# A change to a kernel

A Trainium2 kernel in raw Bass. Each change is traced through the code before it is run; then its result is given, and at the end why.

## The inputs

From the reference program:

~~~python
kernel_name = 'mk_flamingo_gated_d2_seqx_r8_46c3a9'
~~~

The reference program's inputs, by name, type and shape:

~~~text
x: float32 [16, 128, 256]
ctx_2048: float32 [16, 128, 256]
mask_Bx1x2048_fk1: float32 [16, 1, 256]
g_xattn: float32 [2]
g_ffn: float32 [2]
L0_xattn_Wq: float32 [128, 128]
L0_xattn_bq: float32 [128]
L0_xattn_Wk: float32 [128, 128]
L0_xattn_bk: float32 [128]
L0_xattn_Wv: float32 [128, 128]
L0_xattn_bv: float32 [128]
L0_ffn_gate_w: float32 [1024, 256]
L0_ffn_gate_b: float32 [1024]
L0_ffn_val_w: float32 [1024, 256]
L0_ffn_val_b: float32 [1024]
L0_ffn_out_w: float32 [256, 1024]
L0_ffn_out_b: float32 [256]
L1_xattn_q_w: float32 [256, 2048]
L1_xattn_q_b: float32 [2048]
L1_xattn_k_w: float32 [256, 2048]
L1_xattn_k_b: float32 [2048]
L1_xattn_v_w: float32 [256, 2048]
L1_xattn_v_b: float32 [2048]
L1_xattn_ki_w: float32 [256, 2048]
L1_xattn_ki_b: float32 [2048]
L1_xattn_vi_w: float32 [256, 2048]
L1_xattn_vi_b: float32 [2048]
L1_xattn_o_w: float32 [2048, 256]
L1_xattn_o_b: float32 [256]
L1_xattn_nq_s: float32 [2048]
L1_xattn_nkt_s: float32 [2048]
L1_xattn_nki_s: float32 [2048]
L1_ffn_positions: int32 [2, 128]
L1_ffn_ln1_w: float32 [256]
L1_ffn_ln2_w: float32 [256]
L1_ffn_q_w: float32 [3072, 256]
L1_ffn_kv_w: float32 [4160, 256]
L1_ffn_o_w: float32 [256, 2048]
L1_ffn_gate_w: float32 [16, 256]
L1_ffn_w1: float32 [16, 352, 256]
L1_ffn_w2: float32 [16, 256, 176]
L1_ffn_sh_gu_w: float32 [704, 256]
L1_ffn_sh_down_w: float32 [256, 352]
~~~

## The kernel

This version passes the check below. Parts that the changes do not touch are left out, as marked.

~~~python
import numpy as np
from contextlib import ExitStack
import concourse.bass as bass
from concourse import mybir
from concourse.bass import ds
F32 = mybir.dt.float32
F32R = mybir.dt.float32r
BF16 = mybir.dt.bfloat16
ALU = mybir.AluOpType
ACT = mybir.ActivationFunctionType
AX = mybir.AxisListType
P = 128
BATCHES, TOKENS, DIM = 16, 128, 256
KT = DIM // P
NEG = 1.0e6
A_HEADS, A_HD = 16, 8
A_SLOTS = 4
A_TILES = A_HEADS // A_SLOTS
A_ROWS = P // A_SLOTS
# ... lines 20 to 24 left out
class Scope:
    def __init__(self, nc, stack, tag, kept=None):
        self.nc, self.stack, self.tag, self.sems = nc, stack, tag, [] if kept is None else kept.sems
        if kept is None:
# ... lines 29 to 37 left out
    def sem(self, name):
        self.sems.append(self.nc.alloc_semaphore(f"{self.tag}_{name}"))
        return self.sems[-1]
# ... lines 41 to 100 left out
        mm = pe.matmul(bank[:, 0:GW], self.weights[n][:, h, P * k:P * k + P], self.weights[n][:, h, :],
                       start=(h == 0), stop=(h == HEADS - 1))
# ... lines 103 to 113 left out
class TernaryStart:
    FIRST = 12
# ... lines 116 to 131 left out
    def place(self, tm_at, dead_at, qs_at, ks_at, vt_at):
# ... lines 133 to 141 left out
        self.braw = put("braw", [3, 2, B_HID], F32, dead_at + 18 * KT * B_HID)
# ... lines 143 to 148 left out
        small.at = tm_at + 4 * n * DIM
# ... lines 150 to 163 left out
    def load(self, sp):
        for k, w in enumerate(("b_gate_w", "b_val_w", "b_out_w")):
            sp.dma_start(self.raw[:, k, :], self.io[w]).then_inc(self.ld_w[k], 16)
        sp.dma_start(self.braw[:, :, :].rearrange("p w n -> p (w n)"), self.io["b_bias"]).then_inc(self.ld_b, 16)
# ... lines 168 to 189 left out
    def negated_bias(self, act, k):
        act.wait_ge(self.coef_ready, k + 1)
        act.activation(self.bneg[:, k, :], self.braw[:, k, :], ACT.Copy, scale=self.bcoef[:, k:k + 1])\
# ... lines 193 to 199 left out
    def send_scale(self, eng, k, sT, sraw, n):
        eng.wait_ge(self.sT_ready, k + 1)
        for row, lo in enumerate((0, 1, 0)):
            eng.dma_start(sraw[row:row + 1, :].rearrange("o (b t) -> o b t", t=P), sT[lo * n:lo * n + n, :])\
# ... lines 204 to 263 left out
    def bias_rows(self, dve, k):
        dve.wait_ge(self.bneg_ready, k + 1)
        dve.wait_ge(self.blank, 4)
        dve.scalar_tensor_tensor(self.brow[0:3, k, :], self.braw[:, k, :], self.rgw[0:3, k:k + 1],
                                 self.bneg[:, k, :].bitcast(F32), ALU.mult, ALU.add).then_inc(self.brow_ready, 1)
# ... lines 269 to 277 left out
def attend_channels(nc, res, io, gate, work, tern):
    x_sb, ident = res["x"], res["ident"]
    with ExitStack() as stack:
# ... lines 281 to 286 left out
        wh = s.sb("wh", [P, 2 * 512 + P], F32R)
        wl = s.sb("wl", [P, 2 * 512 + P], F32R)
        bext = s.sb("bext", [P, 2 * 512 + P], F32R)
        mext = s.sb("mext", [P, BATCHES * DIM], F32R)
# ... lines 291 to 298 left out
        ch = s.sb("ch", [P, 2, DIM], F32R)
        cl = s.sb("cl", [P, 2, DIM], F32R)
# ... lines 301 to 306 left out
        vT = s.sb("vT", [P, A_BUFS, 2, A_HEADS, A_ROWS])
        ecst = s.sb("ecst", [4 * BATCHES, 2])
# ... lines 309 to 314 left out
        var = s.sb("var", [P, BATCHES])
        half = s.sb("half", [P, BATCHES])
        rstd = s.sb("rstd", [P, BATCHES])
        nbias = s.sb("nbias", [P, BATCHES])
        mx = s.sb("mx", [P, 2, 2, A_HEADS])
# ... lines 320 to 326 stand in the diff
        rden = s.sb("rden", [P, DIM])
        add = s.sb("add", [P, DIM])
        tern.place(tm_at, dead_at, qs_at, ks_at, vt_at)
        S1_BANKS = 3
        proj = [s.ps(f"proj{k}", [P, 2, DIM]) for k in range(2)]
        s1 = [s.ps(f"s1_{k}", [P, 2, DIM]) for k in range(S1_BANKS)]
        s2 = [s.ps(f"s2_{k}", [P, 2, DIM]) for k in range(2)]
        out = s.ps("out", [P, 2, DIM])
        ld_w, ld_b, ld_e, ld_g = s.sem("ld_w"), s.sem("ld_b"), s.sem("ld_e"), s.sem("ld_g")
        ld_x, ld_c, ld_m = ([s.sem(f"{n}{k}") for k in range(2)] for n in ("ld_x", "ld_c", "ld_m"))
        w_hi, w_lo, b_hi, b_ext = s.sem("w_hi"), s.sem("w_lo"), s.sem("b_hi"), s.sem("b_ext")
        m_hi, m_parts, m_ext, blank_ext = s.sem("m_hi"), s.sem("m_parts"), s.sem("m_ext"), s.sem("blank_ext")
        ones_set, blank, tg_ready, tgm_ready = (s.sem(n) for n in ("ones_set", "blank", "tg_ready",
                                                                        "tgm_ready"))
        ln_own, var_ready, rstd_ready = s.sem("ln_own"), s.sem("var_ready"), s.sem("rstd_ready")
        nbias_ready, xn_ready = s.sem("nbias_ready"), s.sem("xn_ready")
        xm_ready, xh_ready, xl_ready = s.sem("xm_ready"), s.sem("xh_ready"), s.sem("xl_ready")
        cm_ready, ch_ready, cl_ready = s.sem("cm_ready"), s.sem("ch_ready"), s.sem("cl_ready")
        q_psum, k_psum, v_psum = s.sem("q_psum"), s.sem("k_psum"), s.sem("v_psum")
        q_hi, k_hi, v_ready = s.sem("q_hi"), s.sem("k_hi"), s.sem("v_ready")
# ... lines 347 to 355 left out
        heads = nc.dram_tensor("a_heads", (2, 2, P, DIM), F32, kind="Internal").ap()
        U = A_HEADS
        ALL = BATCHES * U
        FIRST = 4
        SLOTS = range(-U, ALL + 5 * U)
        CLOSING = 33
        def unit1(t):
            return divmod(t, U) if 0 <= t < ALL else None
        def unit2(t):
            return divmod(t - A_LAG, U) if 0 <= t - A_LAG < ALL else None
        def built(t):
            return t // U + 1 if t // U + 1 < BATCHES else None
        def turned(t):
            b = t // U - 1
            return b if t % U == 2 and 0 <= b < BATCHES else None
# ... lines 371 to 374 left out
        gram_bank = {i: b[:, :, :].rearrange("p a n -> p (a n)") for i, b in ((0, out), (2, proj[0]), (3, s1[0]))}
# ... lines 376 to 378 left out
        def weighed(t):
# ... lines 380 to 382 left out
            return (w // U, w % U // A_SLOTS) if 0 <= w < ALL and w % A_SLOTS == A_SLOTS - 1 else None
        def copied(t):
            b, rest = divmod(t - A_LAG - (12 if t > ALL + 6 else 11), U)
            return (b, rest // 8) if rest % 8 == 0 and 0 <= b < BATCHES else None
        def closed(t):
            b = (t - A_LAG - CLOSING) // U
            return b if (t - A_LAG - CLOSING) % U == 0 and 0 <= b < BATCHES else None
# ... lines 390 to 395 stand in the diff
        REST_POW, REST_BIAS = 21, 26
        GRAM_SLOTS = {0: (0, 24), 2: (239, 16)}
        FILLED, MEASURE, AGGREGATED, DEVIATED, NORMAL = 250, (256, 257, 258, 259), 260, 261, 265
        ABSOLUTE, SUMMED, GAUGED = (254, 257, 260), (259, 263, 267), (260, 264, 268)
        SCALED, CLIPPED = (262, 266, 271), (269, 273, 277)
# ... lines 401 to 410 left out
        def bank_of(b, kind, part):
            return (5 * b + ORDER.index(f"{kind}{part}")) % 2
        def freed(eng, b, kind, part):
            k = 5 * b + ORDER.index(f"{kind}{part}") - 2
            if k < 0:
                return
            pb, i = divmod(k, 5)
            if i < 2:
                eng.wait_ge(q_stack, 2 * pb + i + 1)
            elif i < 4:
                eng.wait_ge(k_stack, 2 * pb + i - 1)
            else:
                eng.wait_ge(v_ready, pb + 1)
        def s1_use(b, u):
            return (U + 1) * b + u + (1 if u >= 3 else 0)
# ... lines 426 to 428 left out
        def s1_free(eng, use):
            b, i = divmod(use - S1_BANKS, U + 1)
# ... lines 431 to 434 left out
            else:
                eng.wait_ge(max_ready, min(U * b + (i if i < 3 else i - 1) + 1, ALL))
        def out_bank(b, half):
            return {(BATCHES - 2, 1): proj[0], (BATCHES - 1, 0): proj[1]}.get((b, half), out)
        def send(eng, p, part):
            for r in range(A_SLOTS):
                a = A_ROWS * r + A_HD * part
                eng.dma_start(heads[p, part].rearrange("(r j d) t -> r d j t", r=A_SLOTS, j=A_TILES)[r],
                              osb[a:a + A_HD, p, :, :]).then_inc(sent[p], 16)
        with nc.Block() as block:
            @block.sync
            def _(sp):
                lo, rest = slice(0, FIRST), slice(FIRST, BATCHES)
                sp.dma_start(x_sb[:, lo, :], io["x"][lo].rearrange("b p n -> p b n")).then_inc(ld_x[0], 16)
                sp.dma_start(wraw[:, 0:512], io["a_wq4"]).then_inc(ld_w, 16)
                sp.dma_start(wraw[:, 512:1024], io["a_wk4"]).then_inc(ld_w, 16)
                sp.dma_start(wraw[:, 1024:1152], io["a_wv"]).then_inc(ld_w, 16)
                sp.dma_start(cst[:, :], io["a_consts"]).then_inc(ld_w, 16)
                sp.dma_start(g[:, :], gate.broadcast_to([P, 1])).then_inc(ld_g, 16)
# ... lines 454 to 460 stand in the diff
                sp.dma_start(ctx_sb[:, rest, :], io["ctx"][rest].rearrange("b p n -> p b n")).then_inc(ld_c[1], 16)
                sp.dma_start(tm[:, rest, :].rearrange("p b n -> p (b n)"),
                             io["mask"][:, FIRST * DIM:].broadcast_to([P, (BATCHES - FIRST) * DIM])).then_inc(ld_m[1], 16)
                def maxima(b):
                    sp.wait_ge(mT_ready, b + 1)
                    for r in range(A_SLOTS):
                        row = A_ROWS * r + 27
                        sp.dma_start(qs[row:row + 1, b % A_BUFS, :, :].bitcast(F32),
                                     mT[A_TILES * r:A_TILES * r + A_TILES, b % 2, :].bitcast(F32))\
                            .then_inc(m_in[b % 2], 16)
                def gather(b):
# ... lines 472 to 497 left out
            def _(pool):
                pool.memset(half[:, :], -0.5).then_inc(blank, 1)
                pool.memset(mext[:, :].bitcast(F32), 0.0).then_inc(blank_ext, 1)
                pool.memset(bext[:, :].bitcast(F32), 0.0).then_inc(blank_ext, 1)
# ... lines 502 to 518 left out
                def rest_c(b):
                    pool.wait_ge(cm_ready, b + 1)
                    after(pool, v_psum, b - 1)
                    pool.tensor_copy(ch[:, b % 2, :], cm[:, b % 2, :]).then_inc(ch_ready, 1)
                    pool.wait_ge(ch_ready, b + 1)
                    pool.tensor_tensor(cl[:, b % 2, :], cm[:, b % 2, :], ch[:, b % 2, :].bitcast(F32), ALU.subtract)\
# ... lines 525 to 545 left out
                for t in SLOTS:
                    b = prepared(t)
                    if b is not None and t % U == 2:
                        centre_x(b)
                        centre_c(b)
                    if b is not None and t % U == 8:
# ... lines 552 to 557 left out
                    if closed(t) is not None and closed(t) < BATCHES - 1:
                        close(closed(t))
                    if t == FILLED:
                        pool.wait_ge(tgm_ready, 14)
                        pool.wait_ge(s2_psum, U * 14)
# ... lines 563 to 568 left out
            def _(act):
                lo = slice(0, FIRST)
                act.dma_start(mraw[:, :], io["mask4"]).then_inc(ld_e, 16)
                act.dma_start(ecst[:, :], io["a_econsts"]).then_inc(ld_e, 16)
                act.dma_start(braw[:, :], io["a_bias"]).then_inc(ld_b, 16)
                act.dma_start(tm[:, lo, :].rearrange("p b n -> p (b n)"),
                              io["mask"][:, 0:FIRST * DIM].broadcast_to([P, FIRST * DIM])).then_inc(ld_m[0], 16)
                act.dma_start(ctx_sb[:, lo, :], io["ctx"][lo].rearrange("b p n -> p b n")).then_inc(ld_c[0], 16)
# ... lines 577 to 579 left out
                act.activation(wh[:, :], wraw[:, :], ACT.Copy).then_inc(w_hi, 1)
                act.wait_ge(ld_b, 16)
                act.activation(bhi[:, :], braw[:, :], ACT.Copy).then_inc(b_hi, 1)
                def normal_x(b):
                    act.wait_ge(nbias_ready, 2 if b >= FIRST else 1)
                    after(act, xm_ready, b - 1)
                    act.activation(xn[:, b % 2, :], x_sb[:, b, :], ACT.Identity, scale=rstd[:, b:b + 1],
                                   bias=nbias[:, b:b + 1]).then_inc(xn_ready, 1)
# ... lines 588 to 592 left out
                def round_piece(b, kind, part):
                    psum_s, hi_s, stack_s, k = (q_psum, q_hi, q_stack, 0) if kind == "q" else (k_psum, k_hi, k_stack, 1)
                    act.wait_ge(psum_s, 2 * b + part + 1)
                    if k == 0:
                        after(act, k_stack, 2 * (b - 1) + part + 1)
                    else:
                        act.wait_ge(q_stack, 2 * b + part + 1)
                    act.activation(hi[:, part, :, :], proj[bank_of(b, kind, part)][:, :, :], ACT.Copy).then_inc(hi_s, 1)
                def read_v(b):
# ... lines 602 to 604 left out
                    act.activation(vT[:, b % A_BUFS, :, :, 0:A_HD],
                                   proj[bank_of(b, "v", 0)][:, :, 0:P].rearrange("p t (h d) -> p t h d", h=A_HEADS),
                                   ACT.Copy).then_inc(v_ready, 1)
                def read_maxima(b):
# ... lines 609 to 611 left out
                    use = (U + 1) * (b + 1) + 3
# ... lines 613 to 618 left out
                def exponential(w):
                    if w % A_SLOTS == 0:
                        after(act, out_psum, w // A_SLOTS + 1 - PR // A_SLOTS)
                    if w == 0:
                        act.wait_ge(b_ext, 1)
                    act.wait_ge(s2_psum, w + 1)
                    act.activation(prob[:, w % PR, :, :], s2_bank(w)[:, :, :], ACT.Exp, scale=1.0 / A_ROOT)\
# ... lines 626 to 632 left out
                for t in SLOTS:
                    if unit2(t):
                        exponential(t - A_LAG)
                    u = t % U
                    if turned(t) is not None:
                        read_maxima(turned(t))
                    if built(t) is not None and u in (1, 5, 9, 13):
                        round_piece(built(t), *PIECES[u - 1])
                    if built(t) is not None and u == 14:
                        read_v(built(t))
                    if prepared(t) is not None and u == 0:
                        normal_x(prepared(t))
                    if copied(t) is not None:
# ... lines 646 to 648 left out
                    if gram_made(t) is not None:
# ... lines 650 to 666 left out
                act.wait_ge(moved[p], 32 * i)
                send(act, p, 1)
                act.wait_ge(sent[p], 128 * (i + 1))
                act.wait_ge(x_done, 3 * (BATCHES - 2))
                act.dma_start(den[:, p, :], heads[p, 1]).then_inc(moved[p], 16)
# ... lines 672 to 706 stand in the diff
                    rows = slice(A_ROWS * r, A_ROWS * r + A_ROWS)
                    use = s1_use(b, u)
                    if t == 0:
                        if u % 8 == 0:
                            pe.wait_ge(q_stack, 2 * b + u // 8 + 1)
# ... lines 712 to 716 left out
                    mm = pe.matmul(s1_bank(b, u)[:, t, :], qs[rows, b % A_BUFS, j, P * t:P * t + P],
                                   ks[rows, b % A_BUFS, j, :], start=True, stop=True)
                    if t == 1:
                        mm.then_inc(s1_psum, 1)
                def second(b, v, t):
                    j, r = v // A_SLOTS, (v + 2) % A_SLOTS
                    rows = slice(A_ROWS * r, A_ROWS * r + A_ROWS)
                    w = U * b + v
                    if t == 0:
                        if v == 0:
                            pe.wait_ge(m_in[b % 2], 64 * (b // 2 + 1))
                        if w < len(s2):
                            pe.wait_ge(max_ready, U)
# ... lines 730 to 735 left out
                    mm = pe.matmul(s2_bank(w)[:, t, :], ks[rows, b % A_BUFS, j, P * t:P * t + P],
                                   qs[rows, b % A_BUFS, j, :], start=True, stop=True)
                    if t == 1:
                        mm.then_inc(s2_psum, 1)
                def turn_maxima(b):
                    use = (U + 1) * (b + 1) + 3
                    pe.wait_ge(max_ready, U * (b + 1))
# ... lines 743 to 746 left out
                def weigh(b, j):
                    pe.wait_ge(prob_ready, U * b + A_SLOTS * (j + 1))
# ... lines 749 to 753 left out
                    if j % 2 == 0 and o is proj[0]:
                        pe.wait_ge(work.gram_lo, work.grams_to(2))
                    if j % 2 == 0 and o is not out:
                        pe.wait_ge(k_stack, 2 * BATCHES)
                        pe.wait_ge(v_ready, BATCHES)
                    if j % 2 == 0 and o is out:
                        after(pe, out_copied, 2 * b + j // 2 if b < BATCHES - 1 else 2 * b - 1)
                    for t in range(2):
                        for v in range(A_SLOTS):
                            r = (v + 2) % A_SLOTS
                            mm = pe.matmul(o[A_ROWS * r:A_ROWS * r + A_ROWS, j % 2, :],
                                           vT[:, b % A_BUFS, t, A_TILES * r + j, :],
                                           prob[:, (U * b + A_SLOTS * j + v) % PR, t, :], start=(t == 0), stop=(t == 1),
                                           skip_group_check=True)
# ... lines 768 to 773 left out
                turn_over(pe, out[:, 0, 0:P], ident, WARM)
                for t in SLOTS:
                    one, two = unit1(t), unit2(t)
                    for c in range(2):
                        if one:
# ... lines 779 to 789 stand in the diff
                            project(b, *PIECES[u], 1)
                        if u == 13:
                            project_v(b)
                    if t in SUMMED:
                        pe.wait_ge(mT_ready, BATCHES)
# ... lines 795 to 806 left out
            def _(dve):
# ... lines 808 to 823 left out
                dve.scalar_tensor_tensor(mparts[:, :], mhi[:, :].bitcast(F32), ecst[:, 1:2], mraw[:, :],
# ... lines 825 to 827 left out
                condense(0, FIRST, 0)
                dve.wait_ge(w_hi, 1)
                dve.wait_ge(ld_w, 16 * 4)
                dve.tensor_tensor(wl[:, :], wraw[:, :], wh[:, :].bitcast(F32), ALU.subtract).then_inc(w_lo, 1)
                mean_bias(0, FIRST, 0)
# ... lines 833 to 839 stand in the diff
                def stack_piece(b, kind, part):
                    hi_s, stack_s, k = (q_hi, q_stack, 0) if kind == "q" else (k_hi, k_stack, 1)
                    t = (qs, ks)[k]
                    dve.wait_ge(hi_s, 2 * b + part + 1)
                    after(dve, s2_psum, U * (b - A_BUFS + 1))
                    dve.scalar_tensor_tensor(t[:, b % A_BUFS, 2 * part:2 * part + 2, :], hi[:, part, :, :].bitcast(F32),
                                             cst[:, k:k + 1], proj[bank_of(b, kind, part)][:, :, :],
                                             ALU.mult, ALU.add).then_inc(stack_s, 1)
                def take_max(b, u):
                    dve.wait_ge(s1_psum, U * b + u + 1)
# ... lines 850 to 854 left out
                def invert(b, k):
                    c = slice(P * k, P * k + P)
# ... lines 857 to 869 left out
                for t in SLOTS:
                    if unit1(t):
                        take_max(*unit1(t))
                    u, b = t % U, built(t)
                    if b is not None and u in (2, 6, 10, 14):
                        stack_piece(b, *PIECES[u - 2])
# ... lines 876 to 884 left out
                    if closed(t + 2) is not None:
                        invert(closed(t + 2), 0)
                    if closed(t) is not None:
# ... lines 888 to 890 left out
                    if gram_made(t) is not None:
# ... lines 892 to 911 left out
                    if t == BIASED:
                        tern.bias_rows(dve, 0)
                        tern.bias_rows(dve, 1)
# ... lines 915 to 917 left out
def bit_linear_ffn(nc, res, out_b, blank_rows, work, tern):
# ... lines 919 to 922 left out
    FIRST, REST = tern.FIRST, BATCHES - tern.FIRST
    POOLED = 4
    with ExitStack() as stack:
# ... lines 926 to 976 left out
        with nc.Block() as block:
# ... lines 978 to 1010 left out
            def _(act):
                def rounded_x(n):
# ... lines 1013 to 1015 left out
                    act.activation(xr[:, n % 2, :], xn_of(n), ACT.Identity, scale=sx[:, n:n + 1], bias=back[:, 0:1])\
# ... lines 1017 to 1028 left out
                def rounded_h(n, c):
                    cols = slice(HALF * c, HALF * c + HALF)
                    act.wait_ge(gh_ready, n + 1)
                    after(act, hq_ready, 2 * (n - 1) + c + 1)
                    act.activation(hr[:, cols], h[:, n % 2, cols], ACT.Identity, scale=gh[:, 2:3], bias=back[:, 0:1])\
# ... lines 1034 to 1124 left out
            def _(dve):
# ... lines 1126 to 1140 left out
                def hidden(n, c):
                    cols = slice(HALF * c, HALF * c + HALF)
# ... lines 1143 to 1158 left out
                def quantise_h(n, c):
                    cols = slice(HALF * c, HALF * c + HALF)
# ... lines 1161 to 1197 left out
GT = GB * TOKENS
UNITS = GROUPS * 4
def pair_of(rows, m, n):
    return rows[:, m // 2, n, :, 2 * P * (m % 2):2 * P * (m % 2) + 2 * P]
def prepare_text_free(nc, work, x_sb, ident, xn, ctx_sb, own_T, image_T, rqs, nrqs, ob, g, loads, fetch, first):
    with ExitStack() as stack:
        s = Scope(nc, stack, "r", work.scope)
        FIRST = 4
# ... lines 1206 to 1238 left out
        with nc.Block() as block:
# ... lines 1240 to 1243 left out
            def _(pool):
# ... lines 1245 to 1252 left out
                def low_context(q):
                    pool.wait_ge(c_hi, q + 1)
                    cols = slice(SPAN * q, SPAN * q + SPAN)
# ... lines 1256 to 1295 left out
            def _(act):
                def high_context(q):
                    cols = slice(SPAN * q, SPAN * q + SPAN)
                    act.activation(image_T[:, q, 0, :, :], raw[:, :, cols], ACT.Copy).then_inc(c_hi, 1)
                def normal_x(n):
                    act.wait_ge(nbias_ready, 1 if n < FIRST else 2)
                    act.activation(xn[:, n, 0:DIM], x_sb[:, n, :], ACT.Identity, scale=rstd[:, n:n + 1],
                                   bias=nbias[:, n:n + 1]).then_inc(xn_ready, 1)
# ... lines 1304 to 1350 left out
            def _(pe):
# ... lines 1352 to 1358 left out
                def gram_rows(w, b):
# ... lines 1360 to 1368 left out
                    y, g_, cols = y_ps[n % 4], b // 4, slice(P * (b % 4), P * (b % 4) + P)
# ... lines 1370 to 1490 left out
class EarlyExpertData:
    def __init__(self, nc, gate_w, gu_w, down_w, ln2_w):
# ... lines 1493 to 1504 left out
        self.rows = low("rows", [P, BATCHES, ROW], F32, EXPERTS * 2 * W_COLS)
# ... lines 1506 to 1551 left out
def attend_tokens(nc, x_sb, ident, image_T, own_T, first, work, rqs, nrqs, ln1, before, early):
    QC = 4 * HD
    scale = float(QHD) ** -0.5
    with ExitStack() as stack:
        s = Scope(nc, stack, "ca", work.scope)
        sources = ((own_T, image_T), (own_T, own_T))
        rows = early.rows
# ... lines 1559 to 1565 left out
        prob, pT = (spare[:, 2 * GT * k:2 * GT * k + 2 * GT].rearrange("p (n b t) -> p n b t", n=2, b=GB)
# ... lines 1567 to 1571 left out
        sums = s.sb("sums", [P, 2, GB])
# ... lines 1573 to 1667 left out
        with nc.Block() as block:
            @block.sync
            def _(sp):
                sp.dma_start(wb, ln1.broadcast_to([P, DIM])).then_inc(ld_n, 16)
                def load(layer, i, part):
                    q = i + QUADS * layer
                    if part == "qk":
                        sp.wait_ge(wqk_lo, q * 4)
                        first.load_qk(sp, layer, i)
                    elif part == "v":
# ... lines 1678 to 1683 left out
                def save(g_):
                    sp.wait_ge(x_added, ADDED + g_)
                    b = slice(GB * g_, GB * g_ + GB)
                    sp.dma_start(before[b].rearrange("b p n -> p b n"), x_sb[:, b, :]).then_inc(saved, 16)
                load(0, 0, "o")
                with sp.Fori(1, QUADS) as i:
                    for part in ("qk", "v", "o"):
                        load(0, i, part)
# ... lines 1692 to 1703 left out
                with sp.Fori(1, QUADS) as i:
                    for part in ("qk", "v", "o"):
                        load(1, i, part)
            @block.scalar
            def _(act):
                def split_qk(layer, i, h):
# ... lines 1710 to 1715 left out
                    c = slice(HD * h, HD * h + HD)
# ... lines 1717 to 1731 left out
                def copy_k(t, layer, k):
# ... lines 1733 to 1735 left out
                    if layer == 0:
                        ins = act.activation(o, i_, ACT.Identity, bias=bqk[:, 1, k % 4:k % 4 + 1])
# ... lines 1738 to 1740 left out
                def exponentials(t, layer, k):
                    g_, p = k // 4, k % 2
                    act.wait_ge(nb_ready, t + 1)
                    for b in range(GB):
                        r = GB * g_ + b
                        ins = act.activation(prob[:, p, b, :], prob[:, p, b, :], ACT.Exp, bias=nb[:, p, b:b + 1],
# ... lines 1747 to 1752 left out
                def round_oT(t, layer, k):
                    act.wait_ge(oT_psum, t + 1)
                    after(act, acc_psum, t - 1)
                    if layer == 0:
                        ins = act.activation(oT_h[:, k % 2, :, :], oT_ps[:, :, :], ACT.Identity,
                                             bias=bv[:, k % 4:k % 4 + 1])
# ... lines 1759 to 1761 left out
                def centre(g_):
                    act.wait_ge(nbias_ready, g_ + 1)
                    act.wait_ge(saved, 16 * (g_ + 1))
                    for b in range(GB):
                        n = GB * g_ + b
                        act.activation(x_sb[:, n, :], x_sb[:, n, :], ACT.Identity, scale=rstd[:, b:b + 1],
                                       bias=nbias[:, b:b + 1]).then_inc(ln_ready, 1)
# ... lines 1769 to 1781 left out
                def body(layer, i):
                    for k in range(16):
# ... lines 1784 to 1799 left out
                        if split_o_turn(k) is not None:
# ... lines 1801 to 1817 left out
            def _(pool):
# ... lines 1819 to 1862 left out
                def body(layer, i):
                    for k in range(16):
# ... lines 1865 to 1874 left out
                        pool.tensor_tensor(prob[:, k % 2, :, :], prob[:, k % 2, :, :],
# ... lines 1876 to 1887 left out
            def _(pe):
# ... lines 1889 to 1892 left out
                def project_qk(t, layer, g_, h, k):
# ... lines 1894 to 1897 left out
                    c = slice(HD * h, HD * h + HD)
# ... lines 1899 to 1902 left out
                def project_v(n, layer, g_, b, turns):
# ... lines 1904 to 1906 left out
                    tok = slice(P * b, P * b + P)
# ... lines 1908 to 1920 left out
                def scores(t, k):
# ... lines 1922 to 1925 left out
                    for b in range(GB):
                        tok = slice(P * b, P * b + P)
                        mm = pe.matmul(s_ps[:, b, :], qk[:, p, 0, tok], qk[:, p, 1, tok], start=True, stop=True)
                    mm.then_inc(s_psum, 1)
                def turn_probs(t, k):
                    pe.wait_ge(prob_ready, t + 1)
                    after(pe, pT_ready, t)
                    for b in range(GB):
                        mm = pe.transpose(pT_ps[:, b, :], prob[:, k % 2, b, :], ident[:, :])
                    mm.then_inc(pT_psum, 1)
                def weigh(t, k):
# ... lines 1937 to 1941 left out
                    c = slice(HD * h, HD * h + HD)
# ... lines 1943 to 1950 left out
                def body(layer, i):
                    last = following(layer, i) is None
                    q = i + QUADS * layer
                    for k in range(16):
# ... lines 1955 to 1957 left out
                        turns = 0 if now is None else len([n for n in TURN if n <= now])
                        if end is not None:
# ... lines 1960 to 1964 left out
                        if end in FLIP:
                            turn(PAIRS + FLIP[end], rows, min(v_count(WHOLE - 1, 0, end + 1), UNITS * WHOLE))
# ... lines 1967 to 1985 left out
                def out_turn(q, k):
# ... lines 1987 to 1992 left out
                    for b in range(GB):
                        ah, al, bh, bl = oT_h[:, p, b, :], oT_l[:, p, b, :], wo_h[:, h, :], wo_l[:, h, :]
                        pe.matmul(acc[:, b, :], ah, bh, start=(h == 0 and b % 2 == 0), stop=False, skip_group_check=True)
                        pe.matmul(acc[:, b, :], ah, bl, start=False, stop=False, skip_group_check=True)
                        mm = pe.matmul(acc[:, b, :], al, bh, start=False, stop=(h == 3), skip_group_check=True)
# ... lines 1998 to 2014 left out
            def _(dve):
# ... lines 2016 to 2022 left out
                def scale_k(i, h):
                    if h == 0:
                        dve.wait_ge(ld_qk, first.qk_loaded(0, i))
                    c = slice(HD * h, HD * h + HD)
# ... lines 2027 to 2034 left out
                def split_qk(layer, i, h):
                    dve.wait_ge(wqk_hi, (i + QUADS * layer) * 4 + h + 1)
                    c = slice(HD * h, HD * h + HD)
# ... lines 2038 to 2045 left out
                def split_o(layer, i, h):
                    c = slice(DIM * h, DIM * h + DIM)
# ... lines 2048 to 2068 left out
                def shift(t, layer, k):
# ... lines 2070 to 2073 left out
                    dve.tensor_tensor(prob[:, p, :, :], s_ps[:, :, :], m, ALU.mult if layer == 0 else ALU.add)\
                       .then_inc(s_read, 1)
                    dve.wait_ge(s_read, t + 1)
                    dve.tensor_reduce(mx[:, p, :], prob[:, p, :, :], AX.X, ALU.max).then_inc(mx_ready, 1)
# ... lines 2078 to 2091 left out
                def add_group(q, k):
# ... lines 2093 to 2096 left out
                    b = slice(GB * g_, GB * g_ + GB)
# ... lines 2098 to 2135 left out
                def shrink(g_):
                    dve.wait_ge(ld_n, 32)
                    dve.wait_ge(rstd_ready, GROUPS + g_ + 1)
                    for b in range(GB):
                        n = GB * g_ + b
                        dve.scalar_tensor_tensor(rows[:, n, 0:DIM], x_sb[:, n, :], rstd[:, b:b + 1], early.ln2[:, :],
# ... lines 2142 to 2146 left out
                def body(layer, i):
                    last = following(layer, i) is None
                    q = i + QUADS * layer
                    for k in range(16):
# ... lines 2151 to 2153 left out
                        if layer == 1 and k == 0 and now is not None:
# ... lines 2155 to 2167 left out
                        if split_o_turn(k) is not None:
# ... lines 2169 to 2237 left out
PLANES = 4
# ... lines 2239 to 2242 left out
class ExpertWeights:
    def __init__(self, nc, stack, w, w2, kept):
        s = Scope(nc, stack, "mw", kept)
        self.w, self.w2 = w, w2
        self.rows = s.sb("rows", [P, X_OWN, ROW])
# ... lines 2248 to 2270 left out
        sem = self.ld_e[n % RAW_BUFS] if n < LATE else self.ld_late[n - LATE]
# ... lines 2272 to 2282 left out
    def tile(self, t):
        n = t % X_BUFS
        if n < X_OWN:
            return self.rows[:, n, :]
# ... lines 2287 to 2308 left out
def sort_and_share(nc, stack, x_sb, ident, first, early, consts, gate, slots, filled, kept):
# ... lines 2310 to 2316 left out
    xT, rows, gw = early.x, early.rows, early.gw
# ... lines 2318 to 2404 left out
    def sync(sp):
# ... lines 2406 to 2416 left out
        sp.dma_start(slots[1:1 + BATCHES * TOKENS, :].rearrange("(g p b) c -> p g b c", g=GROUPS, b=GB),
                     rows[:, :, :].rearrange("p (g b) c -> p g b c", b=GB))\
# ... lines 2419 to 2446 left out
    def down(pe, t):
        (g_, j), p = divmod(t, SH_TILES), t % 2
        r = slice(0, width(j))
# ... lines 2450 to 2456 left out
        for b in range(GB):
            ah, al = (a[r, p, P * b:P * b + P] for a in (hid_h, hid_l))
            pe.matmul(acc[:, b, :], ah, d_h[r, j, :], start=(j == 0 and b % 2 == 0), stop=False,
                      skip_group_check=True)
            pe.matmul(acc[:, b, :], ah, d_l[r, j, :], start=False, stop=False, skip_group_check=True)
            mm = pe.matmul(acc[:, b, :], al, d_h[r, j, :], start=False, stop=(j == SH_TILES - 1),
                           skip_group_check=True)
        mm.then_inc(acc_psum, 1)
    def tensor(pe):
        def turn(i):
# ... lines 2467 to 2469 left out
            for b in range(2):
                for k in range(KT):
                    mm = pe.transpose(turned[m][:, k, b, :], rows[:, 2 * m + b, P * k:P * k + P], ident[:, :])
            mm.then_inc(turned_psum, 1)
        def score(m):
            after(pe, x_lo, m - TURNS[0] + 1)
            ps = score_ps[2 * m // (GB * LAST)]
            for b in range(2 * m, 2 * m + 2):
                tok = slice(P * (b % GB), P * (b % GB) + P)
# ... lines 2479 to 2484 left out
        def tally():
# ... lines 2486 to 2491 left out
            pe.matmul(c_ps[:, 0:BATCHES, :], tri[:, :], chosen[:, :, :], start=True, stop=False,
                      skip_group_check=True)
            for b in range(BATCHES - 1):
                left = BATCHES - 1 - b
                mm = pe.matmul(c_ps[:, b + 1:BATCHES, :], ones[:, :],
                               chosen[:, b:b + 1, :].broadcast_to([P, left, EXPERTS]), start=False,
                               stop=(b == BATCHES - 2), skip_group_check=True)
            mm.then_inc(c_psum, 1)
        def find(b):
# ... lines 2501 to 2505 left out
            for k in range(TOPK):
                mm = pe.matmul(f_ps, in_lane[:, b % DEEP, k, :], named[:, b % DEEP, k, :],
                               start=(b == 0 and k == 0), stop=(b == BATCHES - 1 and k == TOPK - 1),
                               skip_group_check=True)
            mm.then_inc(found_psum, 1)
        def gates_and_values(t):
            (g_, j), p = divmod(t, SH_TILES), t % 2
            r, c = slice(0, width(j)), slice(SH_ROWS * j, SH_ROWS * j + width(j))
# ... lines 2514 to 2549 left out
    def scalar(act):
# ... lines 2551 to 2554 left out
        def gates(t):
            r = slice(0, width(t % SH_TILES))
# ... lines 2557 to 2559 left out
        def round_hid(t):
            r = slice(0, width(t % SH_TILES))
# ... lines 2562 to 2564 left out
        def locate_lanes(b):
            n = ACT_LANES.index(b)
            after(act, found_psum, b - DEEP + 1)
            for k in range(TOPK):
                ins = act.activation(in_lane[:, b % DEEP, k, :], marks[:, TABLE:TABLE + P], ACT.Abs,
                                     bias=back[:, b, k:k + 1])
            ins.then_inc(apart, 1)
            act.wait_ge(apart, n + 1)
            act.activation(in_lane[:, b % DEEP, :, :], in_lane[:, b % DEEP, :, :], ACT.Relu, bias=1.0, scale=-1.0)\
# ... lines 2574 to 2606 left out
    def vector(dve):
# ... lines 2608 to 2617 left out
        def hidden(t):
            p, r = t % 2, slice(0, width(t % SH_TILES))
# ... lines 2620 to 2623 left out
        def rest_hid(t):
            p, r = t % 2, slice(0, width(t % SH_TILES))
# ... lines 2626 to 2628 left out
        def add_group(g_):
            dve.wait_ge(acc_psum, SH_TILES * (g_ + 1))
            b = slice(GB * g_, GB * g_ + GB)
# ... lines 2632 to 2676 left out
        for b in range(GB):
            n = GB * LAST + b
            dve.scalar_tensor_tensor(rows[:, n, 0:DIM], x_sb[:, n, :], rstd[:, b:b + 1], early.ln2[:, :],
# ... lines 2680 to 2713 left out
        dve.tensor_tensor(rows[:, :, DIM:DIM + EXPERTS], sel[:, :, :],
# ... lines 2715 to 2793 left out
    def last_group(dve):
        dve.wait_ge(acc_psum, UNITS_S)
        b = slice(GB * LAST, GB * LAST + GB)
# ... lines 2797 to 2811 left out
def routed_experts(nc, stack, x_sb, ident, first, big, sort, before, slots, results, out, kept):
# ... lines 2813 to 2816 left out
        at = small.at
        small.at += 4 * int(np.prod(shape[1:]))
        return nc.alloc_sbuf_tensor_at(f"t_{name}", shape, dt, offset=at)
    small.at = sort.small
# ... lines 2821 to 2866 left out
    def sync(sp):
        def store(n):
            b = slice(GB * n, GB * n + GB)
# ... lines 2870 to 2940 left out
        for h, (b, w, bank) in enumerate(SUMS):
# ... lines 2942 to 2952 left out
        for row, table, top in ((0, at_gu, 2 * W_COLS), (1, at_d, D_COLS)):
# ... lines 2954 to 2966 left out
    def tensor(pe):
# ... lines 2968 to 3015 left out
        for b, w, bank in SUMS:
            pe.matmul(bank[:, 0:DIM * w], ident[:, :], x_sb[:, b:b + w, :], start=True, stop=False)
        for j in range(PLANES):
# ... lines 3019 to 3021 left out
            for b, w, bank in SUMS:
                part = pl[PLANES * (b // GB) + k][:, b % GB:b % GB + w, :]
                mm = pe.matmul(bank[:, 0:DIM * w], ident[:, :], part, start=False, stop=(j == PLANES - 1))
# ... lines 3025 to 3036 left out
    def vector(dve):
# ... lines 3038 to 3044 left out
        def keep(g_):
            dve.wait_ge(ld_x0, 16 * (g_ + 1))
            b = slice(GB * g_, GB * g_ + GB)
# ... lines 3048 to 3059 left out
        for n in range(GROUPS - 1):
            w = GB if n < GROUPS - 2 else GB - 1
            b = slice(GB * n, GB * n + w)
# ... lines 3063 to 3115 left out
def gated_layers(nc, io, out):
    with ExitStack() as stack:
# ... lines 3118 to 3120 left out
        slots = nc.dram_tensor("token_rows", (1 + BATCHES * TOKENS, ROW), F32, kind="Internal").ap()
        results = nc.dram_tensor("slot_results", (PLANES * PLANE + Y_BUFS * P, DIM), F32, kind="Internal").ap()
        before = nc.dram_tensor("x_before", (BATCHES, TOKENS, DIM), F32, kind="Internal").ap()
        early = EarlyExpertData(nc, io["d_gate_w"], io["d_gu_w"], io["d_down_w"], io["d_ln2"])
# ... lines 3125 to 3135 left out
def lay_out(inputs):
# ... lines 3137 to 3140 left out
    def strips(rows):
        w = np.zeros((A_TILES, A_SLOTS, A_ROWS) + rows.shape[1:], rows.dtype)
        for j in range(A_TILES):
            for r in range(A_SLOTS):
                h = A_TILES * r + j
                for k in range(3):
                    w[j, r, A_HD * k:A_HD * k + A_HD] = rows[A_HD * h:A_HD * h + A_HD]
        return w.reshape((A_TILES * P,) + rows.shape[1:])
# ... lines 3149 to 3151 left out
    rows = np.zeros((4, 2, A_TILES * A_SLOTS, A_ROWS), np.float32)
    rows[:3, 0] = strips(f["L0_xattn_bq"]).reshape(-1, A_ROWS)
    rows[:3, 1] = strips(f["L0_xattn_bk"]).reshape(-1, A_ROWS)
    rows[:3, 0, :, 24:27], rows[:3, 1, :, 24:27], rows[3, 1, :, 24:28] = -NEG * A_ROOT, -1.0, 1.0
    bv = np.zeros((4, P), np.float32)
# ... lines 3157 to 3163 stand in the diff
    out["a_consts"] = np.tile(c, (A_SLOTS, 1))
    def stationary(w):
        return w.T.reshape(-1, P, w.shape[0]).transpose(1, 0, 2).reshape(P, -1)
    for n in ("gate", "val", "out"):
        out[f"b_{n}_w"] = stationary(f[f"L0_ffn_{n}_w"])
# ... lines 3169 to 3207 left out
    tiles = np.arange(TABLE)
# ... lines 3209 to 3215 left out
def kernel(**inputs):
# ... lines 3217 to 3220 left out
    io = {n: nc.dram_tensor(f"in_{n}", a.shape, mybir.dt.from_np(a.dtype), kind="ExternalInput").ap()
          for n, a in arrays.items()}
    out = nc.dram_tensor("out_x", (BATCHES, TOKENS, DIM), F32, kind="ExternalOutput").ap()
# ... lines 3224 to 3226 left out
~~~

## The check

Each version is built for the chip and then run in the instruction-level simulator with its race detector on. The run must end, and the outputs must be finite and agree with the reference within bounds. A version can fail by a data race, a semaphore race, a deadlock, NaN or inf, wrong values, a read of memory that it has not written, or a refusal by the build. The simulator fills memory that was never written with NaN and refuses most reads of bytes that still belong to an earlier tile. The race detector takes semaphore waits and drains, with what follows from them, as order. Queue order serves between TensorE's matmuls and transposes, except in the row-tile case below; on another engine it does not order a compute instruction's write after an earlier compute instruction's read, whatever the distance. It also counts as data races, when nothing orders them, two engines on one PSUM bank and 32-partition quadrant, reads included; two matmuls from different row tiles of one tiling mode into one bank and quadrant; and two Pool instructions in which different Q7 cores both read or both write the same 16 partitions, the cores being counted from each operand's start partition. A wait on an engine's compute instruction covers its earlier compute instructions. Most reads of SBUF or PSUM bytes last written under another tensor's name are refused, padding included.

## Change 1, to the kernel above

~~~diff
--- before.py
+++ after.py
@@ -320,7 +320,7 @@
         mT = s.sb("mT", [A_HEADS, 2, DIM], F32R)
         PR = 8
         prob = s.sb("prob", [P, PR, 2, DIM])
-        early = prob[0:4, :, :, :].rearrange("p a t n -> p (a t n)")
+        early = prob[A_ROWS:A_ROWS + 4, :, :, :].rearrange("p a t n -> p (a t n)")
         braw, bhi = early[:, 0:1152], early[:, 1152:2304].bitcast(F32R)
         osb = s.sb("osb", [P, 2, A_TILES, DIM])
         num, den = (wraw[:, 512 * k:512 * k + 512].rearrange("p (b n) -> p b n", b=2) for k in range(2))
@@ -390,6 +390,7 @@
         def prepared(t):
             b = t // U + 2
             return b if 2 <= b < BATCHES else None
+        EXT = slice(A_ROWS, 2 * A_ROWS)
         PIECES = {0: ("q", 0), 4: ("q", 1), 8: ("k", 0), 12: ("k", 1), 13: ("v", 0)}
         WARM = 40
         MEASURED, CONDENSED = 4, 17
@@ -454,7 +455,7 @@
                 sp.wait_ge(m_parts, 1)
                 sp.wait_ge(blank_ext, 2)
                 for k in range(4):
-                    sp.dma_start(mext[k:k + 1, :].rearrange("o (b n) -> o b n", n=DIM).bitcast(F32),
+                    sp.dma_start(mext[A_ROWS + k:A_ROWS + k + 1, :].rearrange("o (b n) -> o b n", n=DIM).bitcast(F32),
                                  mparts[BATCHES * k:BATCHES * k + BATCHES, :].bitcast(F32)).then_inc(m_ext, 16)
                 work.fetch(sp, 0)
                 sp.dma_start(x_sb[:, rest, :], io["x"][rest].rearrange("b p n -> p b n")).then_inc(ld_x[1], 16)
@@ -672,35 +673,43 @@
                 work.keep_high(act, 3, gram_bank[3])
             @block.tensor
             def _(pe):
+                def bias(b, kind, part):
+                    freed(pe, b, kind, part)
+                    if b == 0 and kind == "q" and part == 0:
+                        pe.wait_ge(b_ext, 1)
+                        pe.wait_ge(m_ext, 64)
+                    o = proj[bank_of(b, kind, part)]
+                    for j in range(2):
+                        if kind == "v":
+                            pe.matmul(o[:, j, 0:P], mext[EXT, DIM * b + P * j:DIM * b + P * j + P], bext[EXT, 1024:1152],
+                                      start=(j == 0), stop=False, skip_group_check=True)
+                        else:
+                            c = 512 * (kind == "k") + P * (2 * part + j)
+                            pe.matmul(o[:, j, :], bext[EXT, c:c + P], mext[EXT, DIM * b:DIM * b + DIM],
+                                      start=(j == 0), stop=False, skip_group_check=True)
                 def project(b, kind, part, j):
                     psum_s, k = (q_psum, 0) if kind == "q" else (k_psum, 1)
                     h, l = ((xh, xl), (ch, cl))[k]
                     if j == 0:
-                        freed(pe, b, kind, part)
                         pe.wait_ge((xl_ready, cl_ready)[k], b + 1)
                         if b == 0 and k == 0 and part == 0:
                             pe.wait_ge(w_lo, 1)
-                            pe.wait_ge(b_ext, 1)
-                            pe.wait_ge(m_ext, 64)
                     c = 512 * k + P * (2 * part + j)
                     w = slice(c, c + P)
                     o = proj[bank_of(b, kind, part)][:, j, :]
-                    pe.matmul(o, bext[:, w], mext[:, DIM * b:DIM * b + DIM], start=True, stop=False)
-                    pe.matmul(o, wh[:, w], h[:, b % 2, :], start=False, stop=False)
-                    pe.matmul(o, wh[:, w], l[:, b % 2, :], start=False, stop=False)
-                    mm = pe.matmul(o, wl[:, w], h[:, b % 2, :], start=False, stop=True)
+                    pe.matmul(o, wh[:, w], h[:, b % 2, :], start=False, stop=False, skip_group_check=True)
+                    pe.matmul(o, wh[:, w], l[:, b % 2, :], start=False, stop=False, skip_group_check=True)
+                    mm = pe.matmul(o, wl[:, w], h[:, b % 2, :], start=False, stop=True, skip_group_check=True)
                     if j == 1:
                         mm.then_inc(psum_s, 1)
                 def project_v(b):
-                    freed(pe, b, "v", 0)
                     w = slice(1024, 1152)
                     for t in range(2):
                         c = slice(P * t, P * t + P)
                         o = proj[bank_of(b, "v", 0)][:, t, 0:P]
-                        pe.matmul(o, mext[:, DIM * b + P * t:DIM * b + P * t + P], bext[:, w], start=True, stop=False)
-                        pe.matmul(o, ch[:, b % 2, c], wh[:, w], start=False, stop=False)
-                        pe.matmul(o, ch[:, b % 2, c], wl[:, w], start=False, stop=False)
-                        mm = pe.matmul(o, cl[:, b % 2, c], wh[:, w], start=False, stop=True)
+                        pe.matmul(o, ch[:, b % 2, c], wh[:, w], start=False, stop=False, skip_group_check=True)
+                        pe.matmul(o, ch[:, b % 2, c], wl[:, w], start=False, stop=False, skip_group_check=True)
+                        mm = pe.matmul(o, cl[:, b % 2, c], wh[:, w], start=False, stop=True, skip_group_check=True)
                     mm.then_inc(v_psum, 1)
                 def first(b, u, t):
                     j, r = divmod(u, A_SLOTS)
@@ -779,11 +788,13 @@
                             first(*one, c)
                         if two:
                             second(*two, c)
+                    u, b = t % U, built(t)
+                    if b is not None and u in PIECES:
+                        bias(b, *PIECES[u])
                     if turned(t) is not None:
                         turn_maxima(turned(t))
                     if weighed(t):
                         weigh(*weighed(t))
-                    u, b = t % U, built(t)
                     if b is not None:
                         if u in (0, 4, 8, 12):
                             project(b, *PIECES[u], 0)
@@ -833,7 +844,8 @@
                 dve.wait_ge(b_hi, 1)
                 dve.wait_ge(ld_b, 16)
                 dve.wait_ge(blank_ext, 2)
-                dve.scalar_tensor_tensor(bext[0:4, :], bhi[:, :].bitcast(F32), ecst[0:4, 0:1], braw[:, :],
+                dve.scalar_tensor_tensor(bext[A_ROWS:A_ROWS + 4, :], bhi[:, :].bitcast(F32),
+                                         ecst[A_ROWS:A_ROWS + 4, 0:1], braw[:, :],
                                          ALU.mult, ALU.add).then_inc(b_ext, 1)
                 dve.wait_ge(vT_blank, 1)
                 dve.memset(vT[:, :, :, :, A_HD:2 * A_HD], 1.0).then_inc(ones_set, 1)
@@ -3157,7 +3169,7 @@
     bv[:3] = f["L0_xattn_bv"]
     out["a_bias"] = np.concatenate([rows.reshape(4, -1), bv], 1)
     out["a_econsts"] = np.zeros((4 * BATCHES, 2), np.float32)
-    out["a_econsts"][2, 0] = out["a_econsts"][BATCHES:2 * BATCHES, 1] = -1.0
+    out["a_econsts"][A_ROWS + 2, 0] = out["a_econsts"][BATCHES:2 * BATCHES, 1] = -1.0
     c = np.zeros((A_ROWS, 2), np.float32)
     c[[*range(16, 24), 26], 0] = -1.0
     c[[*range(8, 16), 25], 1] = -1.0
~~~

### Trace

1. Hunks in order.
- `early` moves from prob partitions 0:4 to 32:36, and `braw`/`bhi` move with it.
- `EXT = slice(32, 64)` is new.
- The four `mext` row DMAs write rows 32..35.
- PE gains `bias`. `project`/`project_v` lose their bias matmul, `freed` and the b_ext/m_ext waits; every remaining product has `start=False`.
- The slot loop calls `bias` after first/second and before `turn_maxima`/`weigh`; `u, b` moves up.
- DVE writes `bext[32:36]` with `ecst[32:36, 0:1]`.
- The host puts -1 at `a_econsts[34, 0]`.

2. Partition agreement of the setup. `braw` and `bhi` are views of prob partitions 32..35. The DMA of `a_bias` (4 x 1152) fills `braw[:, :]`. ACT rounds it into `bhi` on the same partitions after `act.wait_ge(ld_b, 16)`. The DVE op has inputs, pointer scalar and output all at partition 32, count 4, one quadrant. Columns used are 2304 of 8*2*256 = 4096, so the view fits.

3. Does the sign column still hit row k=2? Before, ecst row 2 column 0 was -1 and gave braw - bhi in bext row 2. Now ecst row 34 scales bext row 34, which is 32+2. `ecst` is [64, 2], so row 34 exists. Column 1 keeps rows 16..31 at -1 for `mparts`, whose line uses `ecst[:, 1:2]` only. The other rows multiply bhi by 0 and give braw. The values match those of before.

4. `mext` row 32+k receives `mparts[16k:16k+16]`, the same block as before. Row k of bext pairs with row k of mext, both shifted by 32. The matmul contracts rows 32..63, so rows 36..63 must be zero and written. Pool's `memset(mext[:, :]...)` and `memset(bext[:, :]...)` cover all 128 partitions. SP waits `blank_ext` 2 before its DMAs, and DVE waits `blank_ext` 2 before its write. PE waits `b_ext` 1 and `m_ext` 64 = 4 x 16, the full count. Dropping rows outside 32..63 drops only zeros.

5. Can exponentials overwrite the moved `early` too soon? `if w == 0: act.wait_ge(b_ext, 1)` precedes the first Exp write to prob; DVE's read increments b_ext and ACT's own rounding led to it through `b_hi`. This does not depend on the partition.

6. First slot, t = -16: built = 0, u = 0. `one`, `two`, `turned` and `weighed` are all None: unit1(-16) is None, b = -2 for turned, and w is negative. PE enters `bias(0, "q", 0)`: `freed` has k = -2 and returns, then b_ext and m_ext are waited. Then `project` waits xl_ready 1 and w_lo 1. Before, the same waits stood at the same place with no PE work between them, so reordering them holds back no producer. DVE increments w_lo before b_ext in any case. Later pieces at t = -12, -8, -4, -3 come behind in the PE queue, so they are covered.

7. Written bits, piece q0. bias j=0: `start=True`, 128 output partitions, columns 0..255. By the Trainium skill's PSUM page it clears bits over the whole 2 KiB bank in the written quadrants, then sets those columns. bias j=1: `start=False`, columns 256..511, bits clear, so it overwrites. The three products of j=0 add on columns 0..255, then j=1 adds on 256..511. No second start in the bank intervenes, so neither half loses its bias. For v: columns 0..127 and 256..383, the same pattern; `read_v` takes only `[:, :, 0:P]`.

8. Does another start clear these bits between bias and project? `turn_maxima` runs only at u = 2, where no bias is pending. `weigh` stands between them in the loop body and uses `start=(t == 0)` on `out`, or on proj[0]/proj[1] for batches 14 and 15. The proj forms wait `k_stack` 32 and `v_ready` 16, which need all 16 batches projected; so they cannot stand before the last project without a hang of the base version. The last bias is v of b = 15 at t = 14*16+13 = 237. The gram into proj[0] starts at slot 239. Separate.

9. Bank reuse with `freed` moved earlier in a slot. Taking the order q0, q1, k0, k1, v0:
- b = 1, q0, t = 0: k = 3, waits k_stack 2, the stack DVE does at slot -2.
- q1, t = 4: k = 4, waits v_ready 1, ACT slot -2.
- k0, t = 8: k = 5, waits q_stack 3, DVE slot 2.
- k1, t = 12: k = 6, waits q_stack 4, DVE slot 6.
- v, t = 13: k = 7, waits k_stack 3, DVE slot 10.

DVE `stack_piece` follows ACT's rounding through q_hi/k_hi, so both readers of the bank are done. That leaves no two engines on one bank.

10. Could the earlier wait deadlock? Each wait in step 9 is met by work at least two slots back. DVE at slot t-2 needs `take_max` input from PE slot t-2 and ACT's rounding; ACT's read_maxima at u = 2 needs turn_maxima of that slot. None needs the `turn_maxima` or `weigh` of slot t, which now stand behind `bias` in the loop body. At u = 0 of b = 15 (t = 224) the pattern repeats with k = 73, pb = 14, i = 3, k_stack 30, from DVE slot 222. No cycle.

11. Row tiles. `bias` has K = 32 at partition 32: row tile 1, full 128 columns. Both halves of a piece share that tile. The products have K = 128, a different tiling mode from the 32-row one, while the forbidden case is different row tiles of one mode. first/second use all four 32-row tiles but write s1 and s2 banks, never proj. `weigh` has K = 128. So no two row tiles of one mode meet in a proj bank.

12. Operand legality: lhsT and rhs both start at partition 32 with 32 rows; output starts at 0 with 128 partitions; 256 or 128 columns; all F32R as before. `first` with r = 1 reads `rows` 32:64 likewise. v: lhsT is mext tokens, rhs is bext 1024:1152, the old orientation.

13. Names and completion: `b` is not rebound at loop level in the printed lines between its new place and its use. Reads of bext/mext by `bias` precede the project whose q/k/v_psum increment later users await, so reuse of those bytes stays covered. `ORDER` and `tern.place` internals are left out, but their inputs do not change.

14. Forecast: no fault found. The riskiest access is the 32-row bias write into a proj bank ahead of 128-row accumulation. It is closed by `freed(pe, b, kind, part)` in front, one shared row tile, and `start=(j == 0)` with all else `start=False`. The version should pass.

Verdict before the run: it passes the check (chance of passing: 87 in 100).

### Result

The version passed the check. It also gave the right result on a Trainium2 chip.

## Why change 1 passed

A near version failed with a data race:

~~~text
PsumBankConflict: PSUM bank conflict (core 0): PE WRITE(a_proj1) and the earlier PE WRITE(a_proj1) both use PSUM bank 1, partitions 0-31, and nothing orders them: the earlier instruction is PE instruction #83 and engine PE is only synchronized with PE instructions through #72. PSUM collision: two Tensor Engine matmuls from different row tiles (stationary operands at SBUF partitions 0 and 64, tiling mode 32x128) write the same PSUM bank quadrant (partitions 0-127 and 0-127) without ordering. The PE array runs different row tiles of one tiling mode concurrently; on trn2 this is NRT error 1004 (PSUM_COLLISION) at 4 or more fp32 columns per matmul and silently wrong sums at 1-2 columns.
[cut]
~~~

From that version to this one (the hunks that bear on the fault; 5 others are left out):

~~~diff
--- before.py
+++ after.py
@@ -392,5 +391,5 @@
             b = t // U + 2
             return b if 2 <= b < BATCHES else None
-        SECOND = 2 * A_ROWS
+        EXT = slice(A_ROWS, 2 * A_ROWS)
         PIECES = {0: ("q", 0), 4: ("q", 1), 8: ("k", 0), 12: ("k", 1), 13: ("v", 0)}
         WARM = 40
@@ -464,8 +463,4 @@
                 sp.dma_start(tm[:, rest, :].rearrange("p b n -> p (b n)"),
                              io["mask"][:, FIRST * DIM:].broadcast_to([P, (BATCHES - FIRST) * DIM])).then_inc(ld_m[1], 16)
-                sp.wait_ge(m_ext, 64)
-                sp.wait_ge(b_ext, 1)
-                sp.dma_start(mext[SECOND:SECOND + 4, :].bitcast(F32), mext[0:4, :].bitcast(F32)).then_inc(ext_in, 16)
-                sp.dma_start(bext[SECOND:SECOND + 4, :].bitcast(F32), bext[0:4, :].bitcast(F32)).then_inc(ext_in, 16)
                 def maxima(b):
                     sp.wait_ge(mT_ready, b + 1)
@@ -679,9 +674,4 @@
             @block.tensor
             def _(pe):
-                def bias_rows(b, j):
-                    if b > 0:
-                        pe.wait_ge(ext_in, 32)
-                    lo = SECOND if j == 1 and b > 0 else 0
-                    return slice(lo, lo + A_ROWS)
                 def bias(b, kind, part):
                     freed(pe, b, kind, part)
@@ -689,13 +679,12 @@
                         pe.wait_ge(b_ext, 1)
                         pe.wait_ge(m_ext, 64)
+                    o = proj[bank_of(b, kind, part)]
                     for j in range(2):
-                        rows = bias_rows(b, j)
-                        o = proj[bank_of(b, kind, part)]
                         if kind == "v":
-                            pe.matmul(o[:, j, 0:P], mext[rows, DIM * b + P * j:DIM * b + P * j + P], bext[rows, 1024:1152],
+                            pe.matmul(o[:, j, 0:P], mext[EXT, DIM * b + P * j:DIM * b + P * j + P], bext[EXT, 1024:1152],
                                       start=(j == 0), stop=False, skip_group_check=True)
                         else:
                             c = 512 * (kind == "k") + P * (2 * part + j)
-                            pe.matmul(o[:, j, :], bext[rows, c:c + P], mext[rows, DIM * b:DIM * b + DIM],
+                            pe.matmul(o[:, j, :], bext[EXT, c:c + P], mext[EXT, DIM * b:DIM * b + DIM],
                                       start=(j == 0), stop=False, skip_group_check=True)
                 def project(b, kind, part, j):
~~~

The risky place is the pair of bias matmuls that `bias` puts into one proj bank, back to back. Each contracts 32 rows, so its row tile follows the start partition of its operands. Here both halves take `EXT = slice(A_ROWS, 2 * A_ROWS)`, rows 32 to 63, so both sit in one row tile and TensorE queue order serves.

The near version chose rows per half: `lo = SECOND if j == 1 and b > 0 else 0`. For b > 0, half 0 started at partition 0 and half 1 at `SECOND = 2 * A_ROWS` = 64, both into `o[:, j, :]` of the same bank. The message names exactly that: operands at SBUF partitions 0 and 64, mode 32x128, both writes to `a_proj1`. The halves cover different columns, which does not help, since the conflict goes by bank and quadrant.

The deciding rule is in the message, in the check's text and in the Trainium skill's PSUM page: two matmuls from different row tiles of one mode must not write one bank and quadrant unordered. The 128-row products that follow are of another mode, outside that rule. The values hold because only `start=(j == 0)` clears the bank, and the -1 moved with its row to `a_econsts[A_ROWS + 2, 0]`. This version also gave the right result on a chip.

The trace in hindsight. The forecast was right. Step 11 decided it: "Both halves of a piece share that tile" is what separates this version from the near one. Step 7 closes the written-bit risk and steps 2 to 4 the row shift. The recount agrees: 2304 of 4096 columns, `k_stack` 2 at slot 0, `k_stack` 30 for k = 73, last bias at slot 237. Step 9 takes the piece order as given, because the definition of `ORDER` is left out. Step 8 rests on `GRAM_SLOTS` for 239 and on partly printed `weigh` lines. The pass settles the doubts of step 10 about deadlock and of step 11 about 32-row products followed by 128-row ones in one bank.

To carry over. When matmuls of fewer than 128 contraction rows are moved or split over SBUF partitions, compare the start partitions of all that write one PSUM bank and quadrant: of one tiling mode they must share a row tile or be ordered, even on disjoint columns.
